# A change to a kernel

A Trainium2 kernel in Tile for eight cores. Each change is traced through the code before it is run; then its result is given, and at the end why.

## The inputs

From the reference program:

~~~python
kernel_name = 'mk_seq_preln_d1_jaxref_r8_b6d8a0'
~~~

The reference program's inputs, by name, type and shape, before any split over the cores:

~~~text
L0_attn_x: bfloat16 [16, 512, 128]
L0_attn_wq: bfloat16 [128, 128]
L0_attn_wk: bfloat16 [128, 128]
L0_attn_wv: bfloat16 [128, 128]
L0_attn_wo: bfloat16 [128, 128]
L0_ffn_wqkv: bfloat16 [2, 128, 1536]
L0_ffn_q_scale: bfloat16 [2, 64]
L0_ffn_k_scale: bfloat16 [2, 64]
L0_ffn_wo: bfloat16 [2, 512, 128]
L0_ffn_ln_g: bfloat16 [2, 128]
L0_ffn_ln_b: bfloat16 [2, 128]
L0_ffn_w1: bfloat16 [2, 128, 682]
L0_ffn_b1: bfloat16 [2, 682]
L0_ffn_w2: bfloat16 [2, 341, 128]
L0_ffn_b2: bfloat16 [2, 128]
~~~

## The kernel

This version passes the check below. Lines that stand in the diff are not repeated here, as marked.

~~~python
import math
from contextlib import ExitStack
import numpy as np
import ml_dtypes
import concourse.tile as tile
from concourse import bass, mybir
BF = mybir.dt.bfloat16
F32 = mybir.dt.float32
I32 = mybir.dt.int32
ACTF = mybir.ActivationFunctionType
ALU = mybir.AluOpType
NB, S, D, HS = 2, 512, 128, 256
# ... lines 13 to 18 stand in the diff
    bf = ml_dtypes.bfloat16
    c = {}
    c["ident"] = np.eye(128)
    c["cmat"] = np.eye(128) - 1.0 / 128
    c["inv128"] = np.full((128, 1), 1.0 / 128)
    sel = np.zeros((128, 2))
    sel[:64, 0] = 1
    sel[64:, 1] = 1
    c["sel"] = sel
    pos = np.arange(S)
    fr = 1.0 / 10000.0 ** (np.arange(0, 8, 2) / 8.0)
    ang = np.repeat(pos[:, None] * fr[None, :], 2, axis=-1)
    cos, sin = np.cos(ang).T, np.sin(ang).T
    kinds = {"q": "ABAB", "k": "AABB"}
    tabs = {}
    for nm, parts in kinds.items():
        perm = np.zeros((128, 4, 4, 4, 8))
        tab = np.zeros((4, 4, 8, S))
        for p, kind in enumerate(parts):
            for d in range(8):
                tab[:, p, d] = cos[d] if kind == "A" else sin[d]
                for g in range(4):
                    for j in range(4):
                        base = (4 * g + j) * 8
                        if kind == "A":
                            perm[base + d, g, j, p, d] = 1.0
                        elif d % 2 == 0:
                            perm[base + d + 1, g, j, p, d] = -1.0
                        else:
                            perm[base + d - 1, g, j, p, d] = 1.0
        c["perm" + nm] = perm.reshape(128, 512)
        tabs[nm] = tab.reshape(128, S)
    c["tabq"], c["tabk"] = tabs["q"], tabs["k"]
    half = np.arange(0, 64, 2)
    inv = 1.0 / 10000.0 ** (half / 64.0)
    f = pos[:, None] * inv[None, :]
    base = (half + 0.4 * 64) / (1.4 * 64)
    scale = base[None, :] ** ((pos - S // 2) / 32.0)[:, None]
    def dup(a):
        a = np.concatenate([a, a], axis=1).T
        return np.concatenate([a, a], axis=0)
    r = np.arange(64)
    m = np.zeros((128, 64))
    m[:64] = np.where(r[:, None] >= r[None, :], 0.0, -1e30)
    m[64:] = np.where(r[:, None] <= r[None, :], 0.0, -1e30)
    c["mask2"] = m
    rot = np.zeros((128, 128))
    for h in range(2):
        for d in range(32):
            rot[h * 64 + d + 32, h * 64 + d] = -1.0
            rot[h * 64 + d, h * 64 + d + 32] = 1.0
    c["rot"] = rot
    esel = np.zeros((128, 8, 128))
    for i in range(8):
        for h in range(2):
            esel[2 * i + h, i, 64 * h:64 * h + 64] = 1
    c["esel"] = esel.reshape(128, -1)
    c["cq"], c["ck"] = dup(np.cos(f) * scale), dup(np.cos(f) / scale)
# ... lines 77 to 83 stand in the diff
    names = list(tabs)
    off = {}
    o = 0
    for n in names:
# ... lines 88 to 107 stand in the diff
        grp = (("ident", "cmat", "inv128", "sel"), ("permq", "permk"), ("tabq", "tabk"), ("mask2", "rot", "esel"), ("cq", "ck", "sq", "sk"))
        hold = (cp, fw, cp, cp, fw)
        def cload(eng, gi):
            a = off[grp[gi][0]]
            e = off[grp[gi][-1]] + tabs[grp[gi][-1]].shape[1]
            kw = {} if hold[gi] is cp else {"tag": "qkA", "bufs": 4}
            t = hold[gi].tile([P, e - a], BF, name=f"cst{gi}", **kw)
            for n in grp[gi]:
                C[n] = t[:, off[n] - a:off[n] - a + tabs[n].shape[1]]
            eng.dma_start(out=t[:], in_=cst_d[:, a:e])
            return t
        w1a = cp.tile([P, 4, D], BF, name="w1a")
        nc.sync.dma_start(out=x_sb[:, 0], in_=xin[:, 0])
        cload(nc.scalar, 0)
        for i, n in enumerate(("wq", "wk")):
            nc.sync.dma_start(out=w1a[:, i, :], in_=ins["L0_attn_" + n][:, :])
        cload(nc.scalar, 1)
        for i, n in enumerate(("wv", "wo")):
            nc.sync.dma_start(out=w1a[:, 2 + i, :], in_=ins["L0_attn_" + n][:, :])
        tab1 = cload(nc.scalar, 2)
        nc.sync.dma_start(out=x_sb[:, 1], in_=xin[:, 1])
        rows = cp.tile([20, P], BF, name="rows")
        nc.gpsimd.memset(rows[:], 0.0)
        for i, (n, a, e, c) in enumerate((("q_scale", 0, 64, 0), ("q_scale", 0, 64, 64), ("k_scale", 0, 64, 0), ("k_scale", 0, 64, 64),
                                          ("ln_g", 0, P, 0), ("ln_b", 0, P, 0))):
            k = (0, 0, 1, 1, 2, 3)[i]
            nc.sync.dma_start(out=rows[2 * k:2 * k + 2, c:c + e - a], in_=ins["L0_ffn_" + n][:, a:e])
        for part in range(2):
            for i, (a, n) in enumerate(CH):
                k = 4 + 3 * part + i
                nc.sync.dma_start(out=rows[2 * k:2 * k + 2, 0:n], in_=ins["L0_ffn_b1"][:, part * HID + a:part * HID + a + n])
        wqkv = cp.tile([P, 2, 1536], BF, name="wqkv")
        w1r = cp.tile([P, 2, 2 * HID], BF, name="w1r")
        wo2 = cp.tile([P, 2, 4, D], BF, name="wo2")
        w2 = cp.tile([P, 2, 3, D], BF, name="w2")
        nc.sync.dma_start(out=wqkv[:, 0], in_=ins["L0_ffn_wqkv"][0])
        cload(nc.sync, 3)
        cload(nc.sync, 4)
        nc.sync.dma_start(out=wo2[:].rearrange("p l g n -> p (l g) n"), in_=ins["L0_ffn_wo"].rearrange("l (g p) n -> p (l g) n", p=P))
        nc.sync.dma_start(out=w1r[:], in_=ins["L0_ffn_w1"].rearrange("l d n -> d l n"))
        nc.gpsimd.memset(w2[:, :, 2, :], 0.0)
        for l in range(2):
            nc.sync.dma_start(out=w2[:, l, 0:2, :], in_=ins["L0_ffn_w2"][l, 0:256, :].rearrange("(g p) n -> p g n", p=P))
        nc.sync.dma_start(out=w2[0:85, :, 2, :], in_=ins["L0_ffn_w2"][:, 256:341, :].rearrange("l p n -> p l n"))
        nc.sync.dma_start(out=w2[96:97, :, 2, :], in_=ins["L0_ffn_b2"][:, :].unsqueeze(0))
        nc.sync.dma_start(out=wqkv[:, 1], in_=ins["L0_ffn_wqkv"][1])
        one = cp.tile([1, 1], BF, name="one")
        nc.vector.memset(one[:], 1.0)
        eps5 = cp.tile([P, 1], F32, name="eps5")
        nc.vector.memset(eps5[:], 1e-5)
        x1T = [cp.tile([P, NB, HS], F32, name=f"x1T{h}") for h in range(2)]
        xfT = [cp.tile([P, NB, HS], F32, name=f"xfT{h}") for h in range(2)]
        kTs, vos, ves, rnTs = {}, {}, {}, {}
        for b in range(NB):
            rnTs[b] = cp.tile([P, HS], BF, name=f"rnT{b}")
            nc.gpsimd.memset(rnTs[b][:], 0.0)
            for l in range(2):
                kTs[b, l] = cp.tile([P, 4, 64 + S], BF, name=f"kT{b}{l}")
                nc.gpsimd.memset(kTs[b, l][:, :, 0:64], 0.0)
                vos[b, l] = cp.tile([P, 4, 8, 65], BF, name=f"vo{b}{l}")
                nc.gpsimd.memset(vos[b, l][:, :, :, 64:65], 1.0)
                ves[b, l] = cp.tile([P, 4, 8, 65], BF, name=f"ve{b}{l}")
                nc.gpsimd.memset(ves[b, l][0:64, 0, :, :], 0.0)
        hids = []
        for h in range(2):
            hid = cp.tile([P, 3, S], BF, name=f"hid{h}")
            nc.gpsimd.memset(hid[64:128, 2, :], 0.0)
            nc.gpsimd.memset(hid[96:97, 2, :], 1.0)
            hids.append(hid)
        carry = [cp.tile([P, NB, 1], BF, name=f"carry{s}") for s in range(4)]
        id32 = cp.tile([P, P], F32, name="id32")
        nc.gpsimd.tensor_copy(id32[:], C["ident"])
        wT = {}
        for i, n in enumerate(("q", "k")):
            pt = ps1()
            nc.tensor.matmul(pt[:], lhsT=w1a[:, i, :], rhs=C["perm" + n], start=True, stop=True)
            wT[n] = cp.tile([P, 512], BF, name="wT" + n)
            nc.vector.tensor_copy(wT[n][:], pt[:])
        wvo = cp.tile([P, 2, D], BF, name="wvo")
        pt = ps1((P, 2, D))
# ... lines 188 to 204 stand in the diff
            nc.scalar.activation(ln[:], src, ACTF.Ln, bias=eps)
            nc.scalar.activation(dst, ln[:], ACTF.Exp, scale=-0.5)
        A1 = {}
        def proj1(b):
            xs = x_sb[:, b]
            st = sm.tile([P, 4, 6], F32, name="st")
            mv = sm.tile([P, 4, 2], F32, name="mv")
            for t in range(4):
                nc.vector.bn_stats(out=st[:, t, :], in_=xs[:, t, :])
# ... lines 214 to 220 stand in the diff
                nc.vector.tensor_scalar(xn[:, t, :], xs[:, t, :], mv[:, t, 0:1], rs[:, t:t + 1],
                                        op0=ALU.subtract, op1=ALU.mult)
            pt = ps1(dt=BF)
            for t in range(4):
                nc.tensor.transpose(pt[:, t * P:(t + 1) * P], xn[:, t, :], C["ident"])
            xnT = a1p.tile([P, S], BF, name="xnT")
            nc.vector.tensor_copy(xnT[:], pt[:])
            v = cp.tile([P, 4, 16, 9], BF, name=f"v{b}")
# ... lines 229 to 235 stand in the diff
                    nc.tensor.matmul(pt[:], lhsT=wT[n][:, g * P:(g + 1) * P], rhs=xnT[:], start=True, stop=True)
                    nc.vector.tensor_tensor(qk[:, g, i], pt[:], C["tab" + n], op=ALU.mult)
            qkp(0)
            pv = ps1((P, 4, D))
# ... lines 240 to 249 stand in the diff
            units = (((0, 256), (1, 128)),) if h == 0 else (((0, 256), (1, 256)), ((2, 256), (3, 128)))
            def avs(g, js, where):
                for i, j in enumerate(js):
                    hd = 4 * g + j
                    for q2 in range(2):
                        qt = 2 * h + q2
                        for kt in range(qt + 1):
                            pr, pi, w = where[i, kt]
                            c0 = w - HS + q2 * P
                            nc.tensor.matmul(av[:, q2, hd, :], lhsT=pr[:, pi + c0:pi + c0 + P], rhs=v[:, kt, hd, :],
                                             start=(kt == 0), stop=(kt == qt))
            pend = []
            for g in range(4):
                for jp in range(2):
                    js = (2 * jp, 2 * jp + 1)
                    where = {}
# ... lines 266 to 272 stand in the diff
                                nc.tensor.matmul(sc[:, o:o + w], lhsT=qk[r, g, 1, kt * P:(kt + 1) * P],
                                                 rhs=qk[r, g, 0, (h + 1) * HS - w:(h + 1) * HS], start=True, stop=True)
                                where[i, kt] = (pr, o, w)
                                o += w
                            nc.scalar.activation(pr[:, 0:o], sc[:, 0:o], ACTF.Exp, scale=1.0 / math.sqrt(8.0))
                            if parts[0][0] == 2 * h:
# ... lines 279 to 285 stand in the diff
            for p in pend:
                avs(*p)
            rl = sm.tile([P, 2, 16], F32, name="rla")
            merged = a1p.tile([P, 2, 16, 8], BF, name="merged")
            nc.vector.reciprocal(rl[:], av[:, :, :, 8])
            nc.vector.tensor_tensor(merged[:], av[:, :, :, 0:8], rl[:].unsqueeze(3).to_broadcast([P, 2, 16, 8]), op=ALU.mult)
            pt = ps1((P, HS), BF)
            for t in range(2):
                nc.tensor.transpose(pt[:, t * P:(t + 1) * P], merged[:, t].rearrange("p h d -> p (h d)"), C["ident"])
            mT = a1p.tile([P, HS], BF, name="mT")
            nc.vector.tensor_copy(mT[:], pt[:])
            py = ps1((P, HS))
            nc.tensor.matmul(py[:], lhsT=wvo[:, 1, :], rhs=mT[:], start=True, stop=False)
# ... lines 299 to 334 stand in the diff
        b1c = cp.tile([P, 2, 6], F32, name="b1c")
        def prep(l):
            w = {}
            if l == 0:
                pc = pm((P, 20), BF)
# ... lines 340 to 346 stand in the diff
                for i, (a, n) in enumerate(CH):
                    ci = part * 3 + i
                    cs = part * HID + a
                    nc.tensor.matmul(pb[0:n, ci:ci + 1], lhsT=w1r[:, l, cs:cs + n], rhs=lbs[:, l:l + 1], start=True, stop=True)
# ... lines 351 to 357 stand in the diff
            w["s"] = cp.tile([P, 2, S], BF, name=f"ts{l}")
            for n in ("c", "s"):
# ... lines 360 to 366 stand in the diff
                nc.gpsimd.memset(hT[64:128, :, 0:1], 0.0)
            else:
                nc.gpsimd.tensor_copy(hT[64:128, :, 0:1], carry[s][64:128])
            nc.vector.tensor_copy(hT[64:128, :, 1:HS + 1], xfT[h][64:128])
            nc.vector.tensor_copy(hT[0:64, :, 0:HS], xfT[h][0:64])
            if h == 0:
                nc.gpsimd.tensor_copy(carry[s][64:128], hT[64:128, :, HS:HS + 1])
            return hT
        def attn2(b, h, l):
            w = lw[l]
            hT = HT[h, l][:, b, 0:HS]
            kT, vo, ve, rnT = kTs[b, l], vos[b, l], ves[b, l], rnTs[b]
# ... lines 379 to 385 stand in the diff
                    pt = pm((P, 2, HS))
                    for j in range(2):
                        c0 = a * 512 + (2 * gp + j) * P
                        nc.tensor.matmul(pt[:, j, :], lhsT=wqkv[:, l, c0:c0 + P], rhs=hT, start=True, stop=True)
                    nc.scalar.copy(qkA[:, gp, a], pt[:])
                sqt = tq[:, gp]
                (nc.vector if gp == 0 else nc.gpsimd).tensor_tensor(sqt, qkA[:, gp], qkA[:, gp], op=ALU.mult)
                for a in range(2):
                    for j in range(2):
# ... lines 395 to 401 stand in the diff
            for gp in range(2):
# ... lines 403 to 409 stand in the diff
                nc.tensor.transpose(pr_[:, t * P:(t + 1) * P], yb[:, 16 * t:16 * t + 16], C["ident"])
            nc.vector.tensor_copy(rnT[0:16, :], pr_[:])
            for gp in range(2):
# ... lines 413 to 419 stand in the diff
                nc.tensor.matmul(pv[:], lhsT=hT[:, t * P:(t + 1) * P], rhs=wqkv[:, l, 1024:1536], start=True, stop=True)
                nc.vector.tensor_copy(vo[:, 2 * h + t, :, 0:64], pv[:].rearrange("p (h d) -> p h d", d=64))
            t0 = 2 * h
            nc.sync.dma_start(out=ve[64:128, t0:t0 + 2], in_=vo[0:64, t0:t0 + 2])
            if h == 0:
                nc.sync.dma_start(out=ve[0:64, 1:3], in_=vo[64:128, 0:2])
# ... lines 426 to 463 stand in the diff
                    for j in range(2):
                        for i in range(2):
                            for par in range(2):
                                vv = (vo if par else ve)[:, m, 4 * gp + 2 * j + i, :]
                                nc.tensor.matmul(po[64 * par:64 * par + 64, 2 * j + i, :], lhsT=p2[:, i, j, 2 * m2 + par, :], rhs=vv,
                                                 start=True, stop=True)
                    rl = sm.tile([P, 4], F32, name="rl2")
# ... lines 471 to 477 stand in the diff
                for t in range(2):
                    nc.tensor.transpose(pt[:, g, t * P:(t + 1) * P], on[:, t, 2 * g:2 * g + 2, :].rearrange("p h d -> p (h d)"), C["ident"])
            nc.vector.tensor_copy(oT[:], pt[:])
            py = pm((P, HS))
# ... lines 482 to 523 stand in the diff
                    for t in range(2):
                        c0 = b * HS
                        for i, k in enumerate((128, 128, 97)):
                            nc.tensor.matmul(py[:, b, t, :], lhsT=hid[0:k, i, c0 + t:c0 + HS:2], rhs=w2[0:k, l, i, :], start=(i == 0), stop=False)
                        nc.tensor.matmul(py[:, b, t, :], lhsT=xx[:, b, t::2], rhs=id32[:], start=False, stop=True)
# ... lines 529 to 559 stand in the diff
~~~

## The check

Each version is built for the chip and then run in the instruction-level simulator with its race detector on. The run must end, and the outputs must be finite and agree with the reference within bounds. A version can fail by a data race, a semaphore race, a deadlock, NaN or inf, wrong values, a read of memory that it has not written, or a refusal by the build. The simulator fills memory that was never written with NaN and refuses most reads of bytes that still belong to an earlier tile. Tile gives a tile its slot at its first write; tiles of one tag take their slots in the order in which the code first writes them, while other ready work may be reordered; a deadlock over slots is found when the kernel is built.

## Change 1, to the kernel above

~~~diff
--- before.py
+++ after.py
@@ -13,6 +13,316 @@
 HID = 341
 RG = [list(range(8))]
 CH = ((0, 128), (128, 128), (256, 85))
+class _Base:
+    def __init__(self, pool, shape, dt, name, tag, bufs, psum):
+        self.pool, self.shape, self.dt, self.name = pool, list(shape), dt, name
+        self.tag, self.bufs, self.psum = tag, bufs, psum
+        self.real = None
+        self.acc = []
+        self.n = 0
+        self.slot = None
+        self.end = 0.0
+        self.lastpe = None
+class _V:
+    def __init__(self, base, chain=(), shape=None, box=None):
+        self.base, self.chain = base, chain
+        self.shape = list(base.shape) if shape is None else shape
+        self.box = box
+    def __getitem__(self, idx):
+        if not isinstance(idx, tuple):
+            idx = (idx,)
+        idx = idx + (slice(None),) * (len(self.shape) - len(idx))
+        shape, box = [], []
+        for i, d in zip(idx, self.shape):
+            if isinstance(i, int):
+                box.append((i, i + 1))
+            else:
+                a, e, st = i.indices(d)
+                n = max(0, -(-(e - a) // st))
+                shape.append(n)
+                box.append((a, a + (n - 1) * st + 1))
+        return _V(self.base, self.chain + (("g", idx),), shape, self.box if self.box is not None else box)
+    def _full(self):
+        return self.box if self.box is not None else [(0, d) for d in self.base.shape]
+    def rearrange(self, pat, **kw):
+        def parse(t):
+            out, cur = [], None
+            for w in t.replace("(", " ( ").replace(")", " ) ").split():
+                if w == "(":
+                    cur = []
+                elif w == ")":
+                    out.append(cur)
+                    cur = None
+                elif cur is not None:
+                    cur.append(w)
+                else:
+                    out.append([w])
+            return out
+        lhs, rhs = (parse(t) for t in pat.split("->"))
+        sz = dict(kw)
+        for g, d in zip(lhs, self.shape):
+            p = 1
+            un = None
+            for w in g:
+                if w in sz:
+                    p *= sz[w]
+                else:
+                    un = w
+            if un is not None:
+                sz[un] = d // p
+        shape = []
+        for g in rhs:
+            p = 1
+            for w in g:
+                p *= sz[w]
+            shape.append(p)
+        return _V(self.base, self.chain + (("r", pat, kw),), shape, self._full())
+    def unsqueeze(self, i):
+        s = list(self.shape)
+        s.insert(i, 1)
+        return _V(self.base, self.chain + (("u", i),), s, self._full())
+    def to_broadcast(self, shape):
+        return _V(self.base, self.chain + (("b", list(shape)),), list(shape), self._full())
+    def bitcast(self, dt):
+        return _V(self.base, self.chain + (("c", dt),), self.shape, self._full())
+    def get(self):
+        b = self.base
+        if b.real is None:
+            kw = {"tag": b.tag} if b.tag else {}
+            b.real = b.pool.tile(b.shape, b.dt, name=b.name, bufs=b.bufs, **kw)
+        ap = b.real
+        for c in self.chain:
+            if c[0] == "g":
+                ap = ap[c[1]]
+            elif c[0] == "r":
+                ap = ap.rearrange(c[1], **c[2])
+            elif c[0] == "u":
+                ap = ap.unsqueeze(c[1])
+            elif c[0] == "b":
+                ap = ap.to_broadcast(c[1])
+            else:
+                ap = ap.bitcast(c[1])
+        return ap
+class _Op:
+    __slots__ = ("eng", "fn", "cost", "lat", "preds", "succs", "outs", "ins", "bases", "pri", "npred", "ready", "end", "table", "idx", "grp")
+class _Pool:
+    def __init__(self, rec, pool, bufs, psum=False):
+        self.rec, self.pool, self.bufs, self.psum = rec, pool, bufs, psum
+    def tile(self, shape, dt, name=None, tag="", bufs=None):
+        return _V(_Base(self.pool, shape, dt, name, tag, bufs or self.bufs, self.psum))
+def _hit(a, b):
+    return all(x[0] < y[1] and y[0] < x[1] for x, y in zip(a, b))
+def _free(v):
+    n = 1
+    for d in v.shape[1:]:
+        n *= d
+    return n
+class _Eng:
+    def __init__(self, rec, name, real):
+        self.rec, self.name, self.real = rec, name, real
+    def __getattr__(self, meth):
+        def call(*args, **kw):
+            return self.rec.add(self.name, getattr(self.real, meth), meth, args, kw)
+        return call
+class Recorder:
+    def __init__(self, nc):
+        self.nc = nc
+        self.ops = []
+        for n, e in (("tensor", nc.tensor), ("vector", nc.vector), ("scalar", nc.scalar), ("gpsimd", nc.gpsimd), ("sync", nc.sync)):
+            setattr(self, n, _Eng(self, n, e))
+        self.grp = None
+    def cost(self, eng, meth, out, ins, kw):
+        n = _free(out)
+        if meth == "dma_start":
+            by = n * out.shape[0] * (4 if out.base.dt == F32 else 2)
+            return 0.06, 2.0 + by / 250e3
+        if eng == "tensor":
+            f32 = any(v.base.dt == F32 for v in ins)
+            return max(n / 1200.0 * (4 if f32 else 1), 0.03), 0.22
+        if eng == "scalar":
+            c = n / 1200.0 + (0.06 if ins and ins[0].base.psum else 0.1)
+            if len(ins) > 1:
+                c += 0.09
+            return c, 0.1
+        if eng == "vector":
+            fast = all(v.base.dt == BF for v in ins + [out]) and (meth == "tensor_copy" or not any(v.base.psum for v in ins))
+            fast = fast and meth in ("tensor_copy", "tensor_tensor", "tensor_scalar")
+            return n / 960.0 * (0.5 if fast else 1.0) + 0.07, 0.12
+        if eng == "gpsimd":
+            if meth == "memset":
+                return 0.1 + n / 2000.0, 0.15
+            if meth == "affine_select":
+                return 0.08 + n * 1.08e-3, 0.15
+            if meth == "tensor_copy":
+                return 0.1 + n * 1.0e-3, 0.15
+            return 0.1 + n * 2.0e-3, 0.15
+        return 0.1, 0.1
+    def add(self, eng, real, meth, args, kw, reads=(), writes=(), cost=None):
+        out = kw.get("out", args[0] if args else None)
+        vs = [a for a in list(args) + list(kw.values()) if isinstance(a, _V)]
+        o = _Op()
+        o.eng, o.idx, o.grp = eng, len(self.ops), self.grp
+        outs = [out] if isinstance(out, _V) else []
+        ins = [v for v in vs if v is not out]
+        outs += list(writes)
+        ins += list(reads)
+        o.cost, o.lat = cost if cost else self.cost(eng, meth, outs[0] if outs else ins[0], ins, kw)
+        o.table = None
+        if meth == "activation":
+            o.table = {"Exp": "exp", "Ln": "exp", "Gelu": "gelu"}.get(str(args[2]).split(".")[-1])
+        preds = {}
+        bases = {}
+        for v in ins:
+            b = v.base
+            bases[id(b)] = b
+            for box, p, w in b.acc:
+                if w and _hit(box, v._full()):
+                    preds[p.idx] = 0
+        for v in outs:
+            b = v.base
+            bases[id(b)] = b
+            for box, p, w in b.acc:
+                if _hit(box, v._full()):
+                    if p.idx not in preds or not w:
+                        preds.setdefault(p.idx, 1 if (w and p.eng == eng) else 0)
+            if b.psum and eng == "tensor":
+                if b.lastpe is not None:
+                    preds.setdefault(b.lastpe.idx, 1)
+                b.lastpe = o
+        for v in ins:
+            v.base.acc.append((v._full(), o, False))
+        for v in outs:
+            v.base.acc.append((v._full(), o, True))
+        o.bases = list(bases.values())
+        for b in o.bases:
+            b.n += 1
+        o.preds, o.succs = preds, []
+        o.outs, o.ins = [v.base for v in outs], [v.base for v in ins]
+        def fn():
+            g = lambda a: a.get() if isinstance(a, _V) else a
+            return real(*[g(a) for a in args], **{k: g(a) for k, a in kw.items()})
+        o.fn = fn
+        self.ops.append(o)
+        return o
+    def call(self, eng, fn, reads=(), writes=(), cost=(0.2, 2.0), after=()):
+        o = self.add(eng, lambda: fn(), "call", (), {}, reads, writes, cost)
+        for a in after:
+            o.preds.setdefault(a.idx, 0)
+        return o
+    def claim(self, o, *views):
+        for v in views:
+            if v.base not in o.bases:
+                o.bases.append(v.base)
+                v.base.n += 1
+    def stuck(self, ready):
+        held = {}
+        for o in self.ops:
+            for b in o.bases:
+                if b.slot is not None and b.n > 0:
+                    held.setdefault(b.tag or b.name, {})[id(b)] = b.name
+        want = {}
+        for e, l in ready.items():
+            for o in l:
+                for b in o.bases:
+                    if b.slot is None:
+                        want.setdefault(b.tag or b.name, 0)
+                        want[b.tag or b.name] += 1
+        return (want, {k: len(v) for k, v in held.items()})
+    def issue(self, preload, deadlock=None):
+        ops = self.ops
+        for o in ops:
+            for p, k in o.preds.items():
+                ops[p].succs.append((o, k))
+            o.npred = len(o.preds)
+            o.ready = 0.0
+        for o in reversed(ops):
+            m = 0.0
+            for s, k in o.succs:
+                m = max(m, s.pri + (o.lat if k == 0 else 0.0))
+            o.pri = m + o.cost
+        first, dests = {}, {}
+        for o in ops:
+            for b in o.outs:
+                if b.psum:
+                    first.setdefault(id(b), o)
+            for b in o.ins:
+                if b.psum:
+                    dests.setdefault(id(b), []).extend(o.outs)
+        for k, o in first.items():
+            for b in dests.get(k, ()):
+                if not b.psum and b not in o.bases:
+                    o.bases.append(b)
+                    b.n += 1
+        free = {}
+        gl = {}
+        for o in ops:
+            if o.table == "gelu":
+                gl[o.grp] = gl.get(o.grp, 0) + 1
+        t_eng = {e: 0.0 for e in ("tensor", "vector", "scalar", "gpsimd", "sync")}
+        ready = {e: [o for o in ops if o.eng == e and o.npred == 0] for e in t_eng}
+        table, lock = "exp", None
+        self.log = []
+        left = len(ops)
+        while left:
+            best = None
+            for e, te in t_eng.items():
+                cand = None
+                for o in ready[e]:
+                    st = max(te, o.ready)
+                    ok = True
+                    need = {}
+                    for b in o.bases:
+                        if b.slot is None:
+                            key = (id(b.pool), b.tag or b.name)
+                            fl = free.setdefault(key, [0.0] * b.bufs)
+                            k = need.get(key, 0)
+                            if k >= len(fl):
+                                ok = False
+                                break
+                            need[key] = k + 1
+                            st = max(st, sorted(fl)[k])
+                    if not ok:
+                        continue
+                    if e == "scalar" and o.table and o.table != table:
+                        if lock is not None:
+                            continue
+                        st += 1.3
+                    key = (max(st, te + 0.02), -o.pri, o.idx)
+                    if cand is None or key < cand[0]:
+                        cand = (key, o, st)
+                if cand is not None and (best is None or cand[2] < best[2]):
+                    best = cand
+            if best is None:
+                raise RuntimeError("scheduling deadlock: " + str(self.stuck(ready)))
+            _, o, st = best
+            ready[o.eng].remove(o)
+            for b in o.bases:
+                if b.slot is None:
+                    key = (id(b.pool), b.tag or b.name)
+                    free[key].remove(min(free[key]))
+                    b.slot = key
+            if o.eng == "scalar" and o.table:
+                if o.table != table:
+                    preload(o.table)
+                    table = o.table
+                if o.table == "gelu":
+                    gl[o.grp] -= 1
+                    lock = o.grp if gl[o.grp] else None
+            o.fn()
+            o.end = st + o.cost
+            t_eng[o.eng] = o.end
+            self.log.append((st, o))
+            for b in o.bases:
+                b.n -= 1
+                b.end = max(b.end, o.end + (o.lat if o.eng == "sync" else 0.1))
+                if b.n == 0 and b.bufs and not getattr(b, "keep", False):
+                    free[b.slot].append(b.end)
+            for s, k in o.succs:
+                s.npred -= 1
+                s.ready = max(s.ready, o.end + (o.lat if k == 0 else 0.0))
+                if s.npred == 0:
+                    ready[s.eng].append(s)
+            left -= 1
 def input_shard_spec():
     return {"L0_attn_x": (("core_a", "core_b", "hbm"), None, None)}
 def _tables():
@@ -77,7 +387,8 @@
     c["sq"], c["sk"] = dup(np.sin(f) * scale), dup(np.sin(f) / scale)
     return {k: np.ascontiguousarray(v.astype(np.float32).astype(bf)) for k, v in c.items()}
 def kernel(tc, ins, outs):
-    nc = tc.nc
+    rnc = tc.nc
+    nc = Recorder(rnc)
     out = outs[0]
     P = 128
     tabs = _tables()
@@ -88,20 +399,22 @@
         off[n] = o
         o += tabs[n].shape[1]
     packed = np.concatenate([tabs[n] for n in names], axis=1)
-    cst_d = nc.inline_tensor(packed, name="cst_pack")
+    cst_d = rnc.inline_tensor(packed, name="cst_pack")
     with ExitStack() as es:
-        cp = es.enter_context(tc.sbuf_pool(name="consts", bufs=1))
-        wk = es.enter_context(tc.sbuf_pool(name="work", bufs=2))
-        fw = es.enter_context(tc.sbuf_pool(name="fw", bufs=2))
-        a1p = es.enter_context(tc.sbuf_pool(name="a1p", bufs=2))
-        sm = es.enter_context(tc.sbuf_pool(name="sm", bufs=4))
-        ps_s = es.enter_context(tc.psum_pool(name="ps_s", bufs=2))
-        ps_m = es.enter_context(tc.psum_pool(name="ps_m", bufs=5))
-        ps_a = es.enter_context(tc.psum_pool(name="ps_a", bufs=1))
+        cp = _Pool(nc, es.enter_context(tc.sbuf_pool(name="consts", bufs=1)), 1, False)
+        wk = _Pool(nc, es.enter_context(tc.sbuf_pool(name="work", bufs=2)), 2, False)
+        fw = _Pool(nc, es.enter_context(tc.sbuf_pool(name="fw", bufs=2)), 2, False)
+        a1p = _Pool(nc, es.enter_context(tc.sbuf_pool(name="a1p", bufs=2)), 2, False)
+        sm = _Pool(nc, es.enter_context(tc.sbuf_pool(name="sm", bufs=4)), 4, False)
+        ps_s = _Pool(nc, es.enter_context(tc.psum_pool(name="ps_s", bufs=1)), 1, True)
+        ps_m = _Pool(nc, es.enter_context(tc.psum_pool(name="ps_m", bufs=6)), 6, True)
+        ps_a = _Pool(nc, es.enter_context(tc.psum_pool(name="ps_a", bufs=1)), 1, True)
         def pm(shape=(P, 512), dt=F32):
             return ps_m.tile(list(shape), dt, name="pm", tag="pm")
         def ps1(shape=(P, 512), dt=F32):
-            return ps_s.tile(list(shape), dt, name="sa", tag="sa")
+            return ps_m.tile(list(shape), dt, name="pm", tag="pm")
+        def ph(shape):
+            return ps_s.tile(list(shape), F32, name="ph", tag="ph")
         x_sb = cp.tile([P, NB, 4, D], BF, name="x_sb")
         xin = ins["L0_attn_x"].rearrange("b (t p) d -> p b t d", p=P)
         C = {}
@@ -188,17 +501,6 @@
         for i in range(2):
             nc.tensor.matmul(pt[:, i, :], lhsT=w1a[:, 2 + i, :], rhs=C["ident"], start=True, stop=True)
         nc.vector.tensor_copy(wvo[:], pt[:])
-        def group(*gens):
-            gens = [list(g) if isinstance(g, tuple) else [g, 0] for g in gens]
-            while gens:
-                for g in list(gens):
-                    if g[1] > 0:
-                        g[1] -= 1
-                        continue
-                    try:
-                        next(g[0])
-                    except StopIteration:
-                        gens.remove(g)
         EXPSET = "natural_log_exp_and_others"
         def rsq(dst, src, eps, n):
             ln = sm.tile([P, n], F32, name="ln")
@@ -214,7 +516,6 @@
             for t in range(4):
                 nc.vector.bn_aggr(out=mv[:, t, :], in_=st[:, t, :])
             rs = sm.tile([P, 4], F32, name="rs")
-            yield 2.5, 0.0
             rsq(rs[:], mv[:, :, 1], eps5[:], 4)
             xn = a1p.tile([P, 4, D], BF, name="xn")
             for t in range(4):
@@ -229,7 +530,6 @@
             nc.gpsimd.memset(v[:, :, :, 8:9], 1.0)
             qk = cp.tile([P, 4, 2, S], BF, name=f"qk{b}")
             A1[b] = (qk, v)
-            yield 0.5, 0.3
             def qkp(g):
                 for i, n in enumerate(("q", "k")):
                     pt = (ps1, pm)[i]()
@@ -240,10 +540,8 @@
             for t in range(4):
                 nc.tensor.matmul(pv[:, t, :], lhsT=xnT[:, t * P:(t + 1) * P], rhs=wvo[:, 0, :], start=True, stop=True)
             nc.vector.tensor_copy(v[:, :, :, 0:8], pv[:].rearrange("p t (h d) -> p t h d", d=8))
-            yield 0.2, 0.0
             for g in range(1, 4):
                 qkp(g)
-                yield 0.4, 0.0
         def attn1(b, h):
             qk, v = A1[b]
             av = ps_a.tile([P, 2, 16, 9], F32, name="av", tag="pa")
@@ -266,7 +564,7 @@
                     for parts in units:
                         for i, j in enumerate(js):
                             sc = (pm if h == 0 and i else ps1)((P, 2 * HS))
-                            pr = a1p.tile([P, 2 * HS], BF, name="pr", bufs=10)
+                            pr = a1p.tile([P, 2 * HS], BF, name=f"pr{b}", bufs=6)
                             r = slice(32 * j, 32 * j + 32)
                             o = 0
                             for kt, w in parts:
@@ -279,7 +577,6 @@
                                 dg = pr[:, 0:2 * HS].rearrange("p (k w) -> p k w", k=2)[:, :, 0:P]
                                 nc.gpsimd.affine_select(out=dg, in_=dg, pattern=[[0, 2], [1, P]], compare_op=ALU.is_ge,
                                                         fill=0.0, base=0, channel_multiplier=-1)
-                        yield
                     pend.append((g, js, where))
                     if len(pend) > 1:
                         avs(*pend.pop(0))
@@ -299,36 +596,30 @@
             for t in range(2):
                 nc.tensor.matmul(py[:, t * P:(t + 1) * P], lhsT=x_sb[:, b, 2 * h + t, :], rhs=C["ident"], start=False, stop=(t == 1))
             nc.vector.tensor_copy(x1T[h][:, b, :], py[:])
-            yield 3.5, 0.0
         def lnT(src, dst):
-            hc = pm((P, NB, HS))
+            hc = ph((P, NB, HS))
             nc.tensor.matmul(hc[:], lhsT=C["cmat"], rhs=src, start=True, stop=True)
             hs = wk.tile([P, S], BF, name="hs")
-            yield 0.8, 0.0
             nc.scalar.activation(hs[:], hc[:].rearrange("p b t -> p (b t)"), ACTF.Square)
             vr = pm((P, 4))
             for t in range(4):
                 nc.tensor.matmul(vr[:, t:t + 1], lhsT=hs[:, t * P:(t + 1) * P], rhs=C["inv128"], start=True, stop=True)
             rb4 = sm.tile([P, 4], BF, name="rb4")
-            yield 0.6, 0.5
             rsq(rb4[:], vr[:], eps5[:], 4)
             pb = pm((P, 4, P))
             for t in range(4):
                 nc.tensor.matmul(pb[:, t, :], lhsT=rb4[:, t:t + 1].to_broadcast([P, P]), rhs=C["ident"], start=True, stop=True)
             rb = wk.tile([P, NB, HS], BF, name="rbm")
-            yield 0.6, 0.3
-            last_act[0] = nc.scalar.copy(rb[:], pb[:].rearrange("p (b t) q -> p b (t q)", b=NB))
+            nc.scalar.copy(rb[:], pb[:].rearrange("p (b t) q -> p b (t q)", b=NB))
             nc.vector.tensor_tensor(dst, hc[:], rb[:], op=ALU.mult)
-            yield 1.0, 0.5
         HT = {}
         last_act = [None]
         fins = {}
         def ln2(h):
             x1b = wk.tile([P, NB, HS], BF, name="x1b")
             nc.vector.tensor_copy(x1b[:], x1T[h][:])
-            yield from lnT(x1b[:], xfT[h][:])
+            lnT(x1b[:], xfT[h][:])
             HT[h, 0] = to_h(h, 0)
-            yield 0.8, 0.0
         lw = [None, None]
         cols = cp.tile([P, 20], F32, name="cols")
         lbs = cp.tile([P, 2], BF, name="lbs")
@@ -340,7 +631,6 @@
                 nc.tensor.transpose(pc[:], rows[:], C["ident"][0:20, 0:20])
                 nc.vector.tensor_copy(cols[:], pc[:])
                 nc.vector.tensor_copy(lbs[:], pc[:, 6:8])
-                yield 0.5, 0.0
             col = cols[:].rearrange("p (k l) -> p l k", l=2)[:, l, :]
             pb = pm((P, 6))
             for part in range(2):
@@ -351,7 +641,6 @@
             for ci in range(6):
                 n = CH[ci % 3][1]
                 nc.vector.tensor_tensor(b1c[0:n, l, ci:ci + 1], pb[0:n, ci:ci + 1], col[0:n, 4 + ci:5 + ci], op=ALU.add)
-            yield 0.5, 0.0
             w["w1"] = cp.tile([P, 2 * HID], BF, name=f"w1g{l}")
             nc.gpsimd.tensor_scalar(w["w1"][:], w1r[:, l, :], col[:, 2:3], None, op0=ALU.mult)
             w["c"] = cp.tile([P, 2, S], BF, name=f"tc{l}")
@@ -360,7 +649,6 @@
                 for i, m in enumerate(("q", "k")):
                     nc.vector.tensor_scalar(w[n][:, i, :], C[n + m], col[:, i:i + 1], None, op0=ALU.mult)
             lw[l] = w
-            yield 0.5, 0.0
         def to_h(h, s):
             hT = wk.tile([P, NB, HS + 2], BF, name=f"hT{h}")
             if h == 0:
@@ -379,7 +667,7 @@
             hsl = slice(h * HS, (h + 1) * HS)
             qkA = fw.tile([P, 2, 2, 2, HS], BF, name="qkA", bufs=4)
             tq = fw.tile([P, 2, 2, 2, HS], BF, name="tq", bufs=4)
-            ss = pm((P, 2, 16))
+            ss = ph((P, 2, 16))
             t1s, t2s = [], []
             for gp in range(2):
                 for a in range(2):
@@ -395,7 +683,6 @@
                         for t in range(2):
                             ci = 8 * a + 4 * gp + 2 * j
                             nc.tensor.matmul(ss[:, t, ci:ci + 2], lhsT=sqt[:, a, j, t * P:(t + 1) * P], rhs=C["sel"], start=True, stop=True)
-                yield 0.0, 0.95
             yb = sm.tile([P, 32], BF, name="yb")
             lnt = sm.tile([P, 32], F32, name="lnt")
             nc.vector.tensor_scalar(lnt[:], ss[:].rearrange("p t c -> p (t c)"), 1e-24, None, op0=ALU.max)
@@ -403,7 +690,6 @@
                 t1 = tq[:, gp]
                 nc.vector.tensor_tensor(t1, qkA[:, gp], w["c"][:, :, hsl].unsqueeze(2).to_broadcast([P, 2, 2, HS]), op=ALU.mult)
                 t1s.append(t1)
-            yield 1.6, 0.0
             rsq(yb[:], lnt[:], 0.0, 32)
             pr_ = pm((16, HS), BF)
             for t in range(2):
@@ -413,7 +699,6 @@
                 t2 = qkA[:, gp]
                 nc.vector.tensor_tensor(t2, qkA[:, gp], w["s"][:, :, hsl].unsqueeze(2).to_broadcast([P, 2, 2, HS]), op=ALU.mult)
                 t2s.append(t2)
-            yield 0.7, 0.35
             pvs = []
             for t in range(2):
                 pv = pm()
@@ -426,38 +711,42 @@
             else:
                 nc.sync.dma_start(out=ve[0:64, 3:4], in_=vo[64:128, 2:3])
             qT = fw.tile([P, 4, HS], BF, name="qT")
+            on = fw.tile([P, 2, 8, 64], BF, name="on")
             for gp in range(2):
                 rb = fw.tile([P, 2, 2, HS], BF, name="rb")
                 for a in range(2):
                     pb = pm((P, 2, HS))
                     for j in range(2):
                         i = 4 * a + 2 * gp + j
-                        nc.tensor.matmul(pb[:, j, :], lhsT=C["esel"][:, i * P:(i + 1) * P], rhs=rnT[:], start=True, stop=True)
+                        bm = nc.tensor.matmul(pb[:, j, :], lhsT=C["esel"][:, i * P:(i + 1) * P], rhs=rnT[:], start=True, stop=True)
+                        nc.claim(bm, qT, on)
                     nc.scalar.copy(rb[:, a], pb[:])
                     pq = pm((P, 2, HS))
-                    nc.tensor.matmul(pq[:], lhsT=C["ident"], rhs=t1s[gp][:, a], start=True, stop=False)
+                    qm = nc.tensor.matmul(pq[:], lhsT=C["ident"], rhs=t1s[gp][:, a], start=True, stop=False)
+                    qm.preds.setdefault(bm.idx, 1)
                     nc.tensor.matmul(pq[:], lhsT=C["rot"], rhs=t2s[gp][:, a], start=False, stop=True)
                     dst = qT[:, 2 * gp:2 * gp + 2, :] if a == 0 else kT[:, 2 * gp:2 * gp + 2, 64 + h * HS:64 + (h + 1) * HS]
                     nc.vector.tensor_tensor(dst, pq[:], rb[:, a], op=ALU.mult)
-                yield (0.0 if gp == 0 else 1.5), 0.95
-            on = fw.tile([P, 2, 8, 64], BF, name="on")
             for gp in range(2):
                 p2 = fw.tile([P, 2, 2, 4, 64], BF, name="p2")
                 scs = [pm((P, 2, 4, 64)) for _ in range(2)]
+                mk = []
                 for i in range(2):
-                    nc.tensor.matmul(scs[i][:].rearrange("p j w q -> p (j w) q"), lhsT=C["ident"],
-                                     rhs=C["mask2"].unsqueeze(1).to_broadcast([P, 8, 64]), start=True, stop=False)
+                    mk.append(nc.tensor.matmul(scs[i][:].rearrange("p j w q -> p (j w) q"), lhsT=C["ident"],
+                                     rhs=C["mask2"].unsqueeze(1).to_broadcast([P, 8, 64]), start=True, stop=False))
                 for j in range(2):
                     g = 2 * gp + j
                     for w4 in range(4):
                         wd = 4 * h + w4
                         for i in range(2):
                             r = slice(64 * i, 64 * i + 64)
-                            nc.tensor.matmul(scs[i][:, j, w4, :], lhsT=kT[r, g, 64 * wd:64 * wd + 128],
+                            sm_ = nc.tensor.matmul(scs[i][:, j, w4, :], lhsT=kT[r, g, 64 * wd:64 * wd + 128],
                                              rhs=qT[r, g, 64 * w4:64 * w4 + 64], start=False, stop=(j == 1 and w4 == 3))
+                            for p in sm_.preds:
+                                if p < mk[0].idx:
+                                    mk[i].preds.setdefault(p, 0)
                 for i in range(2):
                     nc.scalar.activation(p2[:, i], scs[i][:], ACTF.Exp, scale=8.0)
-                yield 0.0, 0.95
                 for m2 in range(2):
                     m = 2 * h + m2
                     po = pm((P, 4, 65))
@@ -471,7 +760,6 @@
                     nc.vector.reciprocal(rl[:], po[:, :, 64])
                     nc.vector.tensor_tensor(on[:, m2, 4 * gp:4 * gp + 4, :], po[:, :, 0:64],
                                             rl[:].unsqueeze(2).to_broadcast([P, 4, 64]), op=ALU.mult)
-            yield 3.5, 0.0
             oT = fw.tile([P, 4, HS], BF, name="oT")
             pt = pm((P, 4, HS), BF)
             for g in range(4):
@@ -482,42 +770,40 @@
             for g in range(4):
                 nc.tensor.matmul(py[:], lhsT=wo2[:, l, g, :], rhs=oT[:, g, :], start=(g == 0), stop=(g == 3))
             nc.vector.tensor_tensor(xfT[h][:, b, :], py[:], xfT[h][:, b, :], op=ALU.add)
-            yield 2.0, 0.0
         def mlp(h, l):
             w = lw[l]
             hid = hids[h]
             hT = to_h(h, 2 * l + 1)
-            yield 0.8, 0.0
             hn_ = wk.tile([P, NB, HS], BF, name="hn")
-            yield from lnT(hT[:, :, 0:HS], hn_[:])
+            lnT(hT[:, :, 0:HS], hn_[:])
             hn = hn_[:].rearrange("p b t -> p (b t)")
             if l == 1:
                 xx = x1T[h]
                 nc.gpsimd.tensor_tensor(xx[:], xfT[h][:], x1T[h][:], op=ALU.add)
-            with tc.issue_after(last_act[0].ins):
-                nc.scalar.preload_act_table_set("gelu_and_others")
-            gls = []
+            nc.grp = (h, l)
+            gls, pgs, mms = [], [], []
             for i, (a, n) in enumerate(CH):
                 pg = pm()
-                nc.tensor.matmul(pg[0:n, :], lhsT=w["w1"][:, HID + a:HID + a + n], rhs=hn, start=True, stop=True)
+                mms.append(nc.tensor.matmul(pg[0:n, :], lhsT=w["w1"][:, HID + a:HID + a + n], rhs=hn, start=True, stop=True))
+                pgs.append(pg)
+            for i, (a, n) in enumerate(CH):
                 gl = wk.tile([P, S], BF, name="gl", bufs=3)
-                ga = nc.scalar.activation(gl[0:n, :], pg[0:n, :], ACTF.Gelu, bias=b1c[0:n, l, 3 + i:4 + i])
+                ga = nc.scalar.activation(gl[0:n, :], pgs[i][0:n, :], ACTF.Gelu, bias=b1c[0:n, l, 3 + i:4 + i])
+                for mm in mms:
+                    ga.preds.setdefault(mm.idx, 0)
                 gls.append(gl)
-            with tc.issue_after(ga.ins):
-                nc.scalar.preload_act_table_set(EXPSET)
+            nc.grp = None
             for i, (a, n) in enumerate(CH):
                 gl = gls[i]
                 pa = pm()
                 nc.tensor.matmul(pa[0:n, :], lhsT=w["w1"][:, a:a + n], rhs=hn, start=True, stop=True)
                 nc.vector.scalar_tensor_tensor(hid[0:n, i, :], pa[0:n, :], b1c[0:n, l, i:i + 1], gl[0:n, :], op0=ALU.add, op1=ALU.mult)
-            yield 1.5, 4.0
             if l == 0:
                 py = pm((P, NB, HS))
                 for i, k in enumerate((128, 128, 97)):
                     nc.tensor.matmul(py[:], lhsT=w2[0:k, l, i, :], rhs=hid[0:k, i, :], start=(i == 0), stop=(i == 2))
                 nc.vector.tensor_tensor(xfT[h][:], py[:], xfT[h][:], op=ALU.add)
                 HT[h, 1] = to_h(h, 2)
-                yield 1.5, 0.0
             else:
                 py = pm((P, NB, 2, D))
                 for b in range(NB):
@@ -529,31 +815,44 @@
                 fin = cp.tile([P, NB, 2, D], BF, name=f"fin{h}")
                 nc.vector.tensor_copy(fin[:], py[:])
                 fins[h] = fin
-                yield 0.5, 0.0
-        ev = [nc.dram_tensor(f"every{h}", [8, P, NB * 2 * D], BF) for h in range(2)]
-        def send(cc, h, sem):
-            cc.remote_dma_broadcast_einops(ev[h][:, :, :], fins[h][:].rearrange("p b t d -> p (b t d)"), remote_sem=sem, repeat="R p f -> S R p f")
-        nc.scalar.preload_act_table_set(EXPSET)
-        group(proj1(0))
-        group(attn1(0, 0), proj1(1), (prep(0), 4), (prep(1), 6))
-        group(attn1(1, 0))
-        group(ln2(0))
-        group(attn2(0, 0, 0), attn2(1, 0, 0))
-        group(mlp(0, 0))
-        group(attn1(0, 1))
-        group(attn1(1, 1))
-        group(ln2(1))
-        group(attn2(0, 0, 1), attn2(1, 0, 1), (attn2(0, 1, 0), 5), (attn2(1, 1, 0), 5))
-        group(mlp(0, 1))
-        with tc.collective(replica_groups=RG, shared_outs=[e[:, :, :] for e in ev], sems=2) as cc:
-            send(cc, 0, cc.sems[0])
-            group(mlp(1, 0))
-            group(attn2(0, 1, 1), attn2(1, 1, 1))
-            group(mlp(1, 1))
-            send(cc, 1, cc.sems[1])
-            for h in range(2):
-                cc.wait_inc(cc.sems[h], 16, acquire=[ev[h][:, :, :]])
+        ev = [rnc.dram_tensor(f"every{h}", [8, P, NB * 2 * D], BF) for h in range(2)]
+        def send(h):
+            box["cc"].remote_dma_broadcast_einops(ev[h][:, :, :], fins[h].get().rearrange("p b t d -> p (b t d)"),
+                                                  remote_sem=box["cc"].sems[h], repeat="R p f -> S R p f")
+        proj1(0)
+        proj1(1)
+        prep(0)
+        prep(1)
+        attn1(0, 0)
+        attn1(1, 0)
+        ln2(0)
+        attn2(0, 0, 0)
+        attn2(1, 0, 0)
+        mlp(0, 0)
+        attn1(0, 1)
+        attn1(1, 1)
+        ln2(1)
+        attn2(0, 0, 1)
+        attn2(1, 0, 1)
+        attn2(0, 1, 0)
+        attn2(1, 1, 0)
+        mlp(0, 1)
+        mlp(1, 0)
+        attn2(0, 1, 1)
+        attn2(1, 1, 1)
+        mlp(1, 1)
+        box = {}
+        sets = {"exp": EXPSET, "gelu": "gelu_and_others"}
+        with tc.manual_schedule():
+            rnc.scalar.preload_act_table_set(EXPSET)
+            with tc.collective(replica_groups=RG, shared_outs=[e[:, :, :] for e in ev], sems=2) as cc:
+                box["cc"] = cc
+                s0 = nc.call("gpsimd", lambda: send(0), reads=[fins[0][:]])
+                nc.call("gpsimd", lambda: send(1), reads=[fins[1][:]], after=[s0])
+                nc.issue(lambda t: rnc.scalar.preload_act_table_set(sets[t]))
+                for h in range(2):
+                    cc.wait_inc(cc.sems[h], 16, acquire=[ev[h][:, :, :]])
         for h in range(2):
             for b in range(NB):
-                nc.sync.dma_start(out=out.rearrange("(r b) (h p t) d -> h b r p (t d)", b=NB, h=2, t=2)[h, b],
+                rnc.sync.dma_start(out=out.rearrange("(r b) (h p t) d -> h b r p (t d)", b=NB, h=2, t=2)[h, b],
                                   in_=ev[h].rearrange("r p (b f) -> b r p f", b=NB)[b])
~~~

### Trace

1. The hunks, in the diff's order.
- Recorder classes are added: `_V` views, `_Base`, `_Eng`, and `Recorder.add`, `claim` and `issue`. Instructions are recorded, list-scheduled, then emitted.
- `nc` becomes the recorder and `rnc` the real object. The pools are wrapped. `ps_s` goes 2 to 1, `ps_m` 5 to 6, `ps_a` stays 1. `ps1` moves to tag `pm`, and a new tag `ph` holds `hc` and `ss`.
- `group` and every `yield` go.
- `pr` (10 bufs) becomes `pr{b}` with 6 each.
- `attn2`: `on` moves up, `claim(bm, qT, on)` is added, and there are extra preds on `qm` and on the mask matmuls.
- `mlp`: the three gate matmuls precede the three Gelus, and table preloads move into `issue`.
- The tail: flat calls, `manual_schedule`, the collective, and `send` as a recorded gpsimd call.

2. Are all generators now plain functions? A leftover `yield` would make a call do nothing. `proj1` loses four, `attn1` two, `lnT` four, `ln2` its `yield from` and its `yield`, `prep` three, `attn2` seven, `mlp` five including its `yield from`. The stretches left out of the listing stand in the hunks and hold no other. Every body therefore runs.

3. Does recording lose a dependency? Reads take `if w and _hit(box, v._full())`. Writes take every overlapping access, reads included. A box is fixed by the first index on the base and kept through later slices, so `qk`, `C["ident"][0:20, 0:20]` and `col[0:n, 4 + ci:5 + ci]` keep a box at least as large as what they touch.
   - `affine_select(out=dg, in_=dg)` passes one object twice, so `ins` is empty. The write rule still orders it after the Exp that wrote `pr`, and later `avs` read after it.
   - The loss is harmless.

4. Can accumulation be reordered? `start=True` clears has_written bits over the whole bank for the quadrants written, as the Trainium skill's PSUM page states. A reordered start inside one tile would spoil sums. `b.lastpe` chains all TensorE writes of a base: mask starts before scores in `scs`, and `py` in `attn1` start, then the two adds. The chain holds in the emitted order, and Tile derives its semaphores from that order.

5. Cross-call state in recorded order. `to_h(0, s)` writes `carry[s]` with s = 0 in `ln2(0)`, 1 and 2 in `mlp(0, 0)`, 3 in `mlp(0, 1)`. `to_h(1, s)` follows each: 0 in `ln2(1)`, 1 and 2 in `mlp(1, 0)`, 3 in `mlp(1, 1)`. `kT`, `vo` and `ve` of half 0 are recorded before half 1 for each l. `lw[l]` is set by `prep` before any `attn2`. `fins` exist before `nc.call`. No read precedes its writer.

6. PSUM: 1 + 6 + 1 = 8 banks. `av` is 2·16·9·4 = 1152 B; `pm((P, 4, HS), BF)` is 2048 B; `ph` is at most 2048 B. It fits exactly.

7. SBUF grows by two `pr` slots, 2048 B. Per partition, rounded to 32 B:
   - `cp`: x_sb 2048, cst0 544, cst2 2048, cst3 2432, w1a 1024, rows 256, wqkv 6144, w1r 2752, wo2 2048, w2 1536, one and eps5 64, x1T 4096, xfT 4096, rnT 1024, kT 18432, vo and ve 33280, hid 6144, carry 128, id32 512, wT 2048, wvo 512, v 2304, qk 16384, cols, lbs and b1c 192, w1g 2752, tc and ts 8192, fin 2048: 123040.
   - `fw`: 16384 + 16384 + 5·4096 = 53248.
   - `wk`: 8192 + 3072 + 4224 = 15488.
   - `a1p`: 2048 + 2048 + 12288 + 1024 + 1024 = 18432.
   - `sm`: 2688.
   - Total 212896 against 208·1024 = 212992. It fits with 96 B left, on the skill's approximate figure for usable space.

8. Slots. The recorder frees a slot only after the tile's last recorded access has been emitted, and counts at most `bufs` live. It claims destinations early, so real occupancy is no larger. Real first writes then wait only on earlier emitted instructions. Tag `qkA` is shared by cst1, cst4 and `qkA` under the same key, `b.tag or b.name`. No cycle arises in the emitted program.

9. Can `issue` itself stop with `scheduling deadlock`? `attn1(0, 1)` depends only on `qk` and `v`, so its score matmuls compete for `pr0` with `attn1(0, 0)`. With g = 0 projected, half 0 has four scores (4 of 6 slots), and half 1 may take the other two before g = 1 is ready. Those two are held until `av` is free. One way to stick is all six held by half 1 while half 0, holding `av`, still lacks scores. Priority favours half 0 whenever its scores are ready, and the projections carry still higher priority. Four slots remain circulating unless more gaps occur. The printed lines leave this possible, not shown.

10. The Gelu lock: `ga.preds` waits for all three gate matmuls, and each of these, as first writer of its `pg`, already claims its Gelu's `gl` slot (3), so once the first Gelu goes the other two lack no slot. Older `gl` tiles are freed by VectorE work that needs `pa` banks. The three `pg` banks leave three others for that, though banks waiting for a locked Exp could hold them. No definite cycle is seen.

11. The scores: `mk[i].preds` moves every earlier dependency of the scores onto the mask start, so a mask does not hold a bank while `kT` or `qT` is missing. `claim(bm, qT, on)` takes both slots before a bank is held. Those two holds are closed.

12. The tail: `send` uses `fins[h].get().rearrange`, on the tile itself where the earlier code took `[:]`. `ev[h].rearrange` shows a handle accepting it for DRAM; for a pool tile no line decides. `after=[s0]` keeps the send order, and `reads=[fins[1][:]]` places it after `fin` is copied. `wait_inc` with 16 and `acquire` are unchanged, and the output DMAs follow.

13. Weighing: no data fault appears, and Tile still orders accesses in emitted order. The remaining risks are a scheduler stop over `pr{b}`, the 96 B margin, and the bare-tile `rearrange`. The riskiest new access is the reordered PSUM accumulation, closed by `b.lastpe`. The forecast is a pass, with a build-time deadlock the main alternative.

Verdict before the run: it passes the check (chance of passing: 69 in 100).

### Result

The version was refused by the build.

~~~text
ValueError: Not enough space for pool "sm" with 2.625 kb per partition, max_allocated=0 in MemoryType.SB. There was 2.5625 kb per partition left
Pool allocated at kernel.py:453
~~~

## Trying a fix

The build refuses the last SBUF pool, `sm`: it asks 2.625 kb, which is 2688 B per partition, where 2.5625 kb, 2624 B, were left. The shortfall is 64 B. Step 7 has the right 2688 B for `sm`, but expected 2784 B to be left; the message does not say where the other 160 B are. The line that set this off is the `pr` tile: 10 buffers of 1024 B became 6 under each of two names, 2048 B more. A repair has to free at least 64 B. In `sm`, the tiles `st`, `mv` and `rs` are made only in `proj1`, which is called twice, yet each reserves four slots. Two slots per name hold every instance ever made, and return 192 + 64 + 64 = 320 B.

~~~diff
--- before.py
+++ after.py
@@ -510,11 +510,11 @@
         def proj1(b):
             xs = x_sb[:, b]
-            st = sm.tile([P, 4, 6], F32, name="st")
-            mv = sm.tile([P, 4, 2], F32, name="mv")
+            st = sm.tile([P, 4, 6], F32, name="st", bufs=2)
+            mv = sm.tile([P, 4, 2], F32, name="mv", bufs=2)
             for t in range(4):
                 nc.vector.bn_stats(out=st[:, t, :], in_=xs[:, t, :])
             for t in range(4):
                 nc.vector.bn_aggr(out=mv[:, t, :], in_=st[:, t, :])
-            rs = sm.tile([P, 4], F32, name="rs")
+            rs = sm.tile([P, 4], F32, name="rs", bufs=2)
             rsq(rs[:], mv[:, :, 1], eps5[:], 4)
             xn = a1p.tile([P, 4, D], BF, name="xn")
~~~

`sm` falls to 2368 B against the 2624 B left, so 256 B remain. Each of the three names has two instances and two slots, so none is ever reused and no wait over slots is added. The refusal came before any recording, so it may have hidden a stop of the recorder over `pr0` or `pm`, or a refusal of the bare-tile `rearrange` in `send`. Those stay open; a pass is the likelier outcome. Chance of passing: 76 in 100.

The patched version passed the check.

The run confirms that 320 B cover the shortage; the patched version was not run on a chip. The patch cures the fault and gives up nothing of the change. Fewer `pr{b}` slots would also free space.

"The refusal came before any recording" is false. `sm` is refused at its full size, and `get()` makes tiles only when `issue` runs `o.fn()`, so the recording was complete and `issue` had begun. How far `issue` got the message does not say; the patched run shows that the recorder does not stop and that the bare-tile `rearrange` is accepted.

## Why change 1 failed

The rule that decides the case is that the pools together must fit the space per partition, as the build's message applies it. The SBUF page of the Trainium skill gives that space only as about 208 KiB usable. Before the change one name, `pr`, held ten slots, 10240 bytes, and the growth to twelve slots used up the room that had protected the last pool.

On a chip. The build refuses this version, so no program exists and nothing reaches a chip.

The trace in hindsight. Step 7 went wrong. It found the growth and the right size for `sm`, but closed with "It fits with 96 B left, on the skill's approximate figure for usable space." The real account is 160 bytes tighter than the step's.

The tile sizes it lists agree with the printed shapes at 32-byte padding, the lumped small tiles (`one`, `eps5`, `cols`, `lbs`, `b1c`) included. What went wrong is that the limit was taken as exact, although the step itself called it approximate. Where the 160 bytes go no message shows; a slightly smaller limit or an allocation outside the listed pools is likely.

Step 9 left open a scheduler stop over `pr{b}`. The patched version keeps six slots per name and passed, so no such stop occurs. Step 13 listed the 96 B margin among the risks, but made a build-time deadlock the main alternative, and its forecast of a pass was wrong.

To carry over. When a tile name is split by an index, multiply `bufs` by the number of names and compare the growth with the space left. Where the sum comes within a few hundred bytes of a limit known only approximately, count the fit as unproven.
